# A change to a kernel

A Trainium2 kernel in Tile for eight cores. Each change is traced through the code before it is run; then its result is given, and at the end why.

## The inputs

From the reference program:

~~~python
kernel_name = 'mk_seq_preln_d1_jaxref_r4_40e712'
~~~

The reference program's inputs, by name, type and shape, before any split over the cores:

~~~text
L0_attn_x: bfloat16 [8, 512, 256]
L0_attn_ln1_w: bfloat16 [256]
L0_attn_ln1_b: bfloat16 [256]
L0_attn_q_w: bfloat16 [64, 256]
L0_attn_q_b: bfloat16 [64]
L0_attn_k_w: bfloat16 [64, 256]
L0_attn_k_b: bfloat16 [64]
L0_attn_v_w: bfloat16 [256, 256]
L0_attn_v_b: bfloat16 [256]
L0_attn_o_w: bfloat16 [256, 256]
L0_attn_o_b: bfloat16 [256]
L0_attn_ln2_w: bfloat16 [256]
L0_attn_ln2_b: bfloat16 [256]
L0_attn_f1_w: bfloat16 [1024, 256]
L0_attn_f1_b: bfloat16 [1024]
L0_attn_f2_w: bfloat16 [256, 1024]
L0_attn_f2_b: bfloat16 [256]
L0_ffn_W_fc: bfloat16 [1024, 256]
L0_ffn_ln_w: bfloat16 [1024]
L0_ffn_ln_b: bfloat16 [1024]
L0_ffn_W_proj: bfloat16 [256, 1024]
~~~

## The kernel

This version passes the check below.

~~~python
from contextlib import ExitStack
import concourse.bass as bass
import concourse.tile as tile
from concourse import mybir
from concourse.libnrt import get_dma_mask_from_physical, logical_to_physical_core_id
FP = mybir.dt.float32
BF = mybir.dt.bfloat16
ACT = mybir.ActivationFunctionType
ALU = mybir.AluOpType
AX = mybir.AxisListType
PSUM = bass.MemoryType.PSUM
GROUP = [list(range(8))]
EPS = 1e-5
XV = (0, 1, 2, 3)
EA_HI = 8576 / 2 ** 33
EA_LO = 1e-6 - EA_HI
CORES = ("core_a", "core_b", "hbm")
def input_shard_spec():
    return {
        "L0_attn_x": (CORES, None, None),
        "L0_attn_f1_w": (CORES, None),
        "L0_attn_f1_b": (CORES,),
        "L0_attn_f2_w": (None, CORES),
        "L0_ffn_W_fc": (CORES, None),
        "L0_ffn_W_proj": (None, CORES),
        "L0_ffn_ln_w": (CORES,),
        "L0_ffn_ln_b": (CORES,),
    }
def kernel(tc, ins, outs):
    nc = tc.nc
    with (
        tc.tile_pool(name="const", bufs=1) as cp,
        tc.tile_pool(name="work", bufs=2) as wp,
        tc.tile_pool(name="ptr", bufs=2, space=PSUM) as ptr,
        tc.tile_pool(name="pmm", bufs=5, space=PSUM) as pmm,
        tc.tile_pool(name="psm", bufs=1, space=PSUM) as psm,
    ):
        body(tc, nc, ins, outs, cp, wp, ptr, pmm, psm)
class InOrder:
    def __init__(self, tc, eng):
        self.tc, self.eng, self.last = tc, eng, None
    def pin(self, ins):
        if self.last is not None:
            self.tc.add_manual_dep(
                ins.ins, self.last.ins.name,
                mybir.DependencyInfo(mybir.DependencyClass.NoSync, mybir.DependencyReason.DATA),
                reason="keep_in_program_order",
            )
        self.last = ins
        return ins
    def __getattr__(self, name):
        f = getattr(self.eng, name)
        def call(*a, **k):
            return self.pin(f(*a, **k))
        return call
def body(tc, nc, ins, outs, cp, wp, ptr, pmm, psm):
    out = outs[0]
    x = ins["L0_attn_x"]
    g = lambda n: ins["L0_attn_" + n]
    V, S, G, T, Y = (InOrder(tc, e) for e in (nc.vector, nc.scalar, nc.gpsimd, nc.tensor, nc.sync))
    plan = []
    st8 = {}
    def at(t, fn, *a):
        plan.append((t, len(plan), fn, a))
    wones = cp.tile([128, 256], BF, name="wones")
    V.memset(wones[:], 1.0)
    obr = cp.tile([2, 257], BF, name="obr")
    epl = cp.tile([2, 128], BF, name="epl")
    ident = cp.tile([128, 128], BF, name="ident")
    G.memset(ident[:], 1.0)
    G.affine_select(out=ident[:], in_=ident[:], compare_op=ALU.is_equal, fill=0.0, base=0,
                    pattern=[[1, 128]], channel_multiplier=-1)
    nhalf = cp.tile([128, 4], FP, name="nhalf")
    V.memset(nhalf[:], -0.5)
    ones = wones
    onesf = cp.tile([128, 128], FP, name="onesf")
    V.memset(onesf[:], 1.0)
    vt = cp.tile([128, 4, 257], BF, name="vt")
    V.memset(vt[:, :, 256:257], 1.0)
    m2f = cp.tile([128, 261], FP, name="m2f")
    V.memset(m2f[:].bitcast(BF)[:, 512:514], 1.0)
    V.memset(epl[:], EA_LO)
    V.memset(epl[0:1, :], EA_HI)
    V.memset(obr[:, 256:257], 1.0)
    S.preload_act_table_set("natural_log_exp_and_others")
    xs = cp.tile([128, 4, 256], BF, name="xs")
    xsrc = x[0, :, :].rearrange("(c p) d -> p c d", p=128)
    ow = cp.tile([128, 2, 256], BF, name="ow")
    vw = cp.tile([128, 2, 256], BF, name="vw")
    qk = cp.tile([128, 256], BF, name="qk")
    f1n = cp.tile([128, 256], BF, name="f1n")
    f2n = cp.tile([128, 2, 128], BF, name="f2n")
    fpn = cp.tile([128, 2, 256], BF, name="fpn")
    f2br = cp.tile([128, 256], BF, name="f2br")
    va = cp.tile([128, 2], BF, name="va")
    lbrow = cp.tile([128, 256], BF, name="lbrow")
    vq = cp.tile([128, 1], BF, name="vq")
    vo = cp.tile([128, 2], BF, name="vo")
    vb = cp.tile([128, 5], BF, name="vb")
    vc = cp.tile([128, 2], BF, name="vc")
    def col(t, i, v, n, eng):
        eng.dma_start(t[:, i:i + n], v[:].rearrange("(k p) -> p k", k=n))
    with nc.allow_non_contiguous_dma(reason="vector columns"):
        Y.dma_start(xs[:, 0, :], xsrc[:, 0, :])
        Y.dma_start(qk[0:64, :], g("q_w")[:, :])
        Y.dma_start(qk[64:128, :], g("k_w")[:, :])
        Y.dma_start(lbrow[:], g("ln1_b")[:].unsqueeze(0).to_broadcast([128, 256]))
        Y.dma_start(ow[:], g("o_w")[:, :].rearrange("(k p) d -> p k d", p=128))
        Y.dma_start(vw[:], g("v_w")[:, :].rearrange("(k p) d -> p k d", p=128))
        Y.dma_start(xs[:, 1, :], xsrc[:, 1, :])
        Y.dma_start(f1n[:], g("f1_w")[:, :])
        Y.dma_start(f2n[:], g("f2_w")[:, :].rearrange("(k p) h -> p k h", p=128))
        col(vb, 0, g("ln2_w"), 2, Y)
        col(vb, 2, g("ln2_b"), 2, Y)
        col(vb, 4, g("f1_b"), 1, Y)
        Y.dma_start(obr[:, 0:256], g("o_b")[:].unsqueeze(0).to_broadcast([2, 256]))
        Y.dma_start(xs[:, 2:4, :], xsrc[:, 2:4, :])
        Y.dma_start(fpn[:, 0, :], ins["L0_ffn_W_fc"][:, :])
        Y.dma_start(fpn[:, 1, :].rearrange("p (k h) -> p k h", k=2),
                    ins["L0_ffn_W_proj"][:, :].rearrange("(k p) h -> p k h", p=128))
        col(vc, 0, ins["L0_ffn_ln_w"], 1, Y)
        col(vc, 1, ins["L0_ffn_ln_b"], 1, Y)
        Y.dma_start(f2br[:], g("f2_b")[:].unsqueeze(0).to_broadcast([128, 256]))
        col(va, 0, g("ln1_w"), 2, G)
        G.dma_start(vq[0:64, :], g("q_b")[:].unsqueeze(1))
        G.dma_start(vq[64:128, :], g("k_b")[:].unsqueeze(1))
    mask = cp.tile([128, 128], BF, name="mask")
    identf = cp.tile([128, 128], FP, name="identf")
    def mk_mask():
        G.affine_select(out=mask[:], in_=ones[:, 0:128], compare_op=ALU.is_ge, fill=0.0, base=0,
                        pattern=[[1, 128]], channel_multiplier=-1)
    gs = cp.tile([128, 2], FP, name="gs")
    gr = cp.tile([128, 8, 2], FP, name="gr")
    m1f = cp.tile([128, 257], FP, name="m1f")
    w12f = cp.tile([128, 8, 257], FP, name="w12f")
    w34f = cp.tile([128, 8, 261], FP, name="w34f")
    m1, w12, m2, w34 = (t[:].bitcast(BF) for t in (m1f, w12f, m2f, w34f))
    o = [cp.tile([128, 256], BF, name=f"o{c}") for c in range(4)]
    every = [cp.tile([128, 8, 256], BF, name=f"every{c}") for c in range(4)]
    vaf = cp.tile([128, 2], FP, name="vaf")
    uq = cp.tile([128, 1], FP, name="uq")
    uv = cp.tile([128, 2], FP, name="uv")
    uvb = cp.tile([128, 2], BF, name="uvb")
    vqf = cp.tile([128, 2], FP, name="vqf")
    vbf = cp.tile([128, 5], FP, name="vbf")
    vcf = cp.tile([128, 2], FP, name="vcf")
    qkT = cp.tile([128, 2, 128], BF, name="qkT")
    woT = cp.tile([128, 2, 256], BF, name="woT")
    wvo = cp.tile([128, 2, 256], BF, name="wvo")
    vbo = cp.tile([1, 256], BF, name="vbo")
    def four(shape, dt, nm, n=4):
        return [cp.tile(shape, dt, name=f"{nm}{c}") for c in range(n)]
    xn = four([128, 256], BF, "xn")
    y0 = four([128, 256], BF, "y0")
    xf = four([128, 256], BF, "xf")
    y1 = four([128, 256], FP, "y1")
    res = four([128, 256], FP, "res")
    hn = four([128, 256], BF, "hn")
    x1 = four([128, 256], FP, "x1")
    x1l = four([128, 256], FP, "x1l")
    zn = four([128, 256], BF, "zn")
    xnT = four([128, 2, 128], BF, "xnT")
    hnT = four([128, 2, 256], BF, "hnT", 2)
    znT = four([128, 2, 256], BF, "znT", 2)
    phq = four([64, 128], BF, "phq")
    phk = four([64, 128], BF, "phk")
    g1 = four([128, 8, 256], BF, "g1", 2)
    g2 = four([128, 8, 256], BF, "g2", 2)
    g2s = four([128, 8, 256], BF, "g2s", 2)
    mv0 = four([128, 2], FP, "mv0")
    mv1 = four([128, 2], FP, "mv1")
    mv2 = four([128, 2], FP, "mv2")
    tt = four([128, 4], FP, "tt")
    rs = four([128, 5], FP, "rs")
    csr = cp.tile([128, 256], FP, name="csr")
    lbr = cp.tile([128, 256], FP, name="lbr")
    with ExitStack() as stack:
        def enter():
            st8["cc"] = stack.enter_context(tc.collective(
                replica_groups=GROUP, sems=7,
                shared_outs=[gr[:], w12f[:], w34f[:]] + [e[:] for e in every]))
            for one in st8["cc"].barrier_signals:
                if one.engine == mybir.EngineType.Pool:
                    tc.add_manual_dep(one, G.last.ins.name,
                                      mybir.DependencyInfo(mybir.DependencyClass.NoSync, mybir.DependencyReason.DATA),
                                      reason="keep_in_program_order")
        def bcast(i, dst, src):
            cc = st8["cc"]
            inc = cc.remote_dma_broadcast_einops(dst, src, remote_sem=cc.sems[i], repeat="R p f -> S p R f")
            G.pin(cc.last_trigger)
            cc.wait_inc(cc.sems[i], inc, acquire=[dst])
        def lnexp(c, i):
            n = 2 if i == 0 else 1
            l = wp.tile([128, n], FP, name=f"lg{n}", bufs=4)
            S.activation(l[:], tt[c][:, i:i + n], ACT.Ln)
            S.activation(rs[c][:, i:i + n], l[:], ACT.Exp, scale=-0.5)
        def power(c, i):
            G.tensor_tensor(rs[c][:, i:i + 1], tt[c][:, i:i + 1], nhalf[:, 0:1], ALU.pow)
        def bn(src, nm, c):
            st = st8["bn", nm, c] = wp.tile([128, 6], FP, name="bn" + nm, bufs=4)
            V.bn_stats(st[:], src)
        def ag(mv, nm, c, i, m_=1.0, a_=EPS):
            V.bn_aggr(mv[:], st8["bn", nm, c][:])
            V.tensor_scalar(tt[c][:, i:i + 1], mv[:, 1:2], m_, a_, ALU.mult, ALU.add)
        def va_cast():
            V.tensor_copy(vaf[:], va[:])
        def dots_q():
            j = wp.tile([128, 256], BF, name="jq")
            V.scalar_tensor_tensor(j[:], qk[:], 1.0, lbrow[:], ALU.mult, ALU.mult, accum_out=uq[:])
        def vq_cast():
            V.tensor_tensor(vqf[:, 0:1], vq[:], uq[:], ALU.add)
            V.tensor_scalar(vqf[:, 1:2], vqf[:, 0:1], 1.0, None, ALU.add)
        def dots_v(k):
            j = wp.tile([128, 256], BF, name="jv")
            V.scalar_tensor_tensor(j[:], vw[:, k, :], 1.0, lbrow[:], ALU.mult, ALU.mult, accum_out=uv[:, k:k + 1])
        def uv_cast():
            V.tensor_tensor(uvb[:], vo[:], uv[:], ALU.add)
        def vb_cast():
            V.tensor_copy(vbf[:], vb[:])
        def vo_load():
            with nc.allow_non_contiguous_dma(reason="vector columns"):
                col(vo, 0, g("v_b"), 2, G)
        def tr2(src):
            p = ptr.tile([128, 2, 128], BF, name="p", tag="tr")
            for k in range(2):
                T.transpose(p[:, k, :], src(k), ident[:])
            return p
        def wo_t(k):
            st8["wo", k] = tr2(lambda m: ow[:, m, k * 128:(k + 1) * 128])
        def wo_e(k):
            S.copy(woT[:, k, :].rearrange("p (m f) -> p m f", m=2), st8["wo", k][:])
        def qk_t():
            st8["qk"] = tr2(lambda k: qk[:, k * 128:(k + 1) * 128])
        def qk_e():
            for k in range(2):
                S.activation(qkT[:, k, :], st8["qk"][:, k, :], ACT.Copy, scale=vaf[:, k:k + 1])
        def wvo_m():
            for d in range(2):
                p = st8["wvo", d] = pmm.tile([128, 256], FP, name="pw", tag="mm")
                for k in range(2):
                    T.matmul(p[:], vw[:, k, d * 128:(d + 1) * 128], woT[:, k, :], start=k == 0, stop=k == 1)
        def wvo_e(d):
            S.activation(wvo[:, d, :], st8["wvo", d][:], ACT.Copy, scale=vaf[:, d:d + 1])
        def vbo_m():
            pb = st8["vbo"] = psm.tile([1, 256], FP, name="pb", tag="sm")
            for k in range(2):
                T.matmul(pb[:], uvb[:, k:k + 1], woT[:, k, :], start=k == 0, stop=k == 1)
        def vbo_e():
            V.tensor_tensor(vbo[:], st8["vbo"][:], obr[0:1, 0:256], ALU.add)
        def bn0(c):
            bn(xs[:, c, :], "a", c)
        def ag0(c):
            ag(mv0[c], "a", c, 0, 1.0 + EPS, EPS * EPS)
        def ag0b(c):
            V.tensor_scalar(tt[c][:, 1:2], mv0[c][:, 1:2], EPS, None, ALU.add)
        def rho_(c):
            V.scalar_tensor_tensor(rs[c][:, 4:5], rs[c][:, 1:2], tt[c][:, 0:1], rs[c][:, 0:1], ALU.mult, ALU.mult)
        def xn_(c):
            V.tensor_scalar(xn[c][:], xs[:, c, :], mv0[c][:, 0:1], rs[c][:, 0:1], ALU.subtract, ALU.mult)
        def y0_(c):
            G.tensor_tensor(y0[c][:], xn[c][:], rs[c][:, 4:5].to_broadcast([128, 256]), ALU.mult)
        def xf_add(c):
            G.tensor_tensor(xf[c][:], xs[:, c, :], f2br[:], ALU.add)
        def xn_t(c):
            st8["xn", c] = tr2(lambda k: xn[c][:, k * 128:(k + 1) * 128])
        def xn_e(c):
            (V.tensor_copy if c in XV else S.copy)(xnT[c][:], st8["xn", c][:])
        def qk_m(c):
            pq = st8["pq", c] = pmm.tile([128, 128], FP, name="pq", tag="mm")
            for k in range(2):
                T.matmul(pq[:], qkT[:, k, :], xnT[c][:, k, :], start=k == 0, stop=k == 1)
        def exp_(c):
            pq = st8["pq", c]
            e = st8["e", c] = wp.tile([128, 128], BF, name="e", bufs=4)
            S.activation(e[:], pq[:], ACT.Exp, bias=vqf[:, 0:1])
            z = st8["z", c] = wp.tile([128, 128], BF, name="z", bufs=4)
            S.activation(z[:], pq[:], ACT.Identity, bias=vqf[:, 1:2])
        def phi_(c):
            e, z = st8["e", c], st8["z", c]
            V.scalar_tensor_tensor(phq[c][:], e[0:64, :], 1.0, z[0:64, :], ALU.min, ALU.max)
            V.scalar_tensor_tensor(phk[c][:], e[64:128, :], 1.0, z[64:128, :], ALU.min, ALU.max)
        def v_m(c):
            p = st8["pv", c] = pmm.tile([128, 256], FP, name="pv", tag="mm")
            for k in range(2):
                T.matmul(p[:], xnT[c][:, k, :], wvo[:, k, :], start=k == 0, stop=False)
            T.matmul(p[:], ones[0:1, 0:128], vbo[:], start=False, stop=True)
        def v_e(c):
            S.copy(vt[:, c, 0:256], st8["pv", c][:])
        def sc_m(c):
            ps = st8["psd", c] = pmm.tile([128, 128], FP, name="psd", tag="mm")
            T.matmul(ps[:], phk[c][:], phq[c][:], start=True, stop=True)
        def so_m(c):
            ps = st8["ps", c] = pmm.tile([128, 3, 128], FP, name="ps", tag="mm")
            for j in range(c):
                T.matmul(ps[:, j, :], phk[j][:], phq[c][:], start=True, stop=True)
        def sc_e(c):
            st8["sd", c] = wp.tile([128, 128], BF, name="scd", bufs=4)
            V.tensor_tensor(st8["sd", c][:], st8["psd", c][:], mask[:], ALU.mult)
        def so_e(c):
            st8["sc", c] = wp.tile([128, 3, 128], BF, name="sc", bufs=3)
            S.copy(st8["sc", c][:, 0:c, :], st8["ps", c][:, 0:c, :])
        def av_m(c):
            pa = st8["pa", c] = pmm.tile([128, 257], FP, name="pa", tag="mm")
            T.matmul(pa[:], epl[:], obr[:], start=True, stop=False)
            for j in range(c):
                T.matmul(pa[:], st8["sc", c][:, j, :], vt[:, j, :], start=False, stop=False)
            T.matmul(pa[:], st8["sd", c][:], vt[:, c, :], start=False, stop=True)
        def den_(c):
            pa = st8["pa", c]
            d = st8["den", c] = wp.tile([128, 2], FP, name="den", bufs=4)
            V.reciprocal(d[:, 1:2], pa[:, 256:257])
        def y1_(c):
            V.scalar_tensor_tensor(y1[c][:], st8["pa", c][:, 0:256], st8["den", c][:, 1:2], y0[c][:], ALU.mult, ALU.add)
        def bn1(c):
            bn(y1[c][:], "b", c)
        def ag1(c):
            ag(mv1[c], "b", c, 2)
        def res_(c):
            G.tensor_tensor(res[c][:], xf[c][:], y1[c][:], ALU.add)
        def hn_(c):
            V.tensor_scalar(hn[c][:], y1[c][:], mv1[c][:, 0:1], rs[c][:, 2:3], ALU.subtract, ALU.mult)
        def hn_t(c):
            st8["hn", c] = tr2(lambda k: hn[c][:, k * 128:(k + 1) * 128])
        def hn_e(c):
            S.copy(hnT[c // 2][:, :, (c % 2) * 128:(c % 2 + 1) * 128], st8["hn", c][:])
        def f1_t():
            st8["f1"] = tr2(lambda k: f1n[:, k * 128:(k + 1) * 128])
        def f1_e():
            u = st8["f1u"] = wp.tile([128, 2, 128], BF, name="f1u")
            S.copy(u[:], st8["f1"][:])
        def f1_s(k):
            G.tensor_tensor(m1[:, k * 128:(k + 1) * 128], st8["f1u"][:, k, :],
                            vb[:, k:k + 1].to_broadcast([128, 128]), ALU.mult)
        def f1_b():
            pb = st8["f1b"] = psm.tile([128, 1], FP, name="pb", tag="sm")
            for k in range(2):
                T.matmul(pb[:], st8["f1u"][:, k, :], vb[:, 2 + k:3 + k], start=k == 0, stop=k == 1)
        def f1_bv():
            V.tensor_tensor(m1f[:, 256:257], st8["f1b"][:], vbf[:, 4:5], ALU.add)
        def f2_t():
            st8["f2"] = tr2(lambda m: f2n[:, m, :])
        def f2_e():
            S.copy(m1[:, 256:512].rearrange("p (m f) -> p m f", m=2), st8["f2"][:])
        def gamma_sum():
            for i in range(2):
                j = wp.tile([128, 256], BF, name="junk")
                S.activation(j[:], fpn[:, i, :], ACT.Abs, accum_out=gs[:, i:i + 1])
        def q_g():
            gt = st8["gt"] = wp.tile([128, 2], FP, name="gt")
            V.tensor_reduce(gt[:], gr[:].rearrange("p r a -> p a r"), axis=AX.X, op=ALU.add)
        def q_gm():
            gt = st8["gt"]
            pg = st8["pg"] = psm.tile([128, 2], FP, name="pg", tag="sm")
            T.matmul(pg[:], onesf[:], gt[:], start=True, stop=True)
        def q_th():
            pg = st8["pg"]
            th = st8["th"] = wp.tile([128, 2, 2], FP, name="th")
            n = 0.5 / (1024 * 256)
            V.tensor_scalar(th[:, 0, :], pg[:], n, 0.5e-6, ALU.mult, ALU.add)
            V.tensor_scalar(th[:, 1, :], pg[:], -n, -0.5e-6, ALU.mult, ALU.add)
        def q_a(i):
            a = st8["qa", i] = wp.tile([128, 256], BF, name="qa")
            G.tensor_scalar(a[:], fpn[:, i, :], st8["th"][:, 1, i:i + 1], None, ALU.is_lt)
        def q_s(i):
            q = st8["qs", i] = wp.tile([128, 256], BF, name="qs")
            V.scalar_tensor_tensor(q[:], fpn[:, i, :], st8["th"][:, 0, i:i + 1], st8["qa", i][:], ALU.is_gt, ALU.subtract)
        def q_t(i):
            st8["qt", i] = tr2(lambda k: st8["qs", i][:, k * 128:(k + 1) * 128])
        def q_e0():
            S.copy(m2[:, 0:256].rearrange("p (m f) -> p m f", m=2), st8["qt", 0][:])
        def q_e1():
            pu = st8["pu"] = wp.tile([128, 2, 128], BF, name="pu")
            S.copy(pu[:], st8["qt", 1][:])
        def q_e2():
            G.tensor_tensor(m2[:, 256:512].rearrange("p (m f) -> p m f", m=2), st8["pu"][:],
                            vc[:, 0:1].unsqueeze(2).to_broadcast([128, 2, 128]), ALU.mult)
        def q_c():
            pc = st8["pc"] = psm.tile([128, 2, 2], FP, name="pc", tag="sm")
            for m in range(2):
                T.matmul(pc[:, m, :], st8["pu"][:, m, :], vc[:], start=True, stop=True)
        def q_cv():
            V.tensor_copy(m2f[:, 257:261], st8["pc"][:].rearrange("p a b -> p (a b)"))
        def identf_():
            V.tensor_copy(identf[:], ident[:])
        def rows_v():
            ct = st8["ct"] = wp.tile([128, 4], FP, name="ct")
            V.tensor_reduce(ct[:], w34f[:, :, 257:261].rearrange("p r a -> p a r"), axis=AX.X, op=ALU.add)
        def rows_m():
            ct = st8["ct"]
            pr = st8["pr"] = psm.tile([128, 2, 2, 128], FP, name="pr", tag="sm")
            for t in range(2):
                for m in range(2):
                    T.matmul(pr[:, t, m, :], ct[:, 2 * m + t:2 * m + t + 1].to_broadcast([128, 128]), identf[:],
                             start=True, stop=True)
        def rows_e():
            S.copy(csr[:], st8["pr"][:, 0, :, :].rearrange("p a b -> p (a b)"))
            S.copy(lbr[:], st8["pr"][:, 1, :, :].rearrange("p a b -> p (a b)"))
        def f1_up(h, b):
            p = st8["pf", h, b] = pmm.tile([128, 256], FP, name="pf", tag="mm")
            for k in range(2):
                T.matmul(p[:], w12[:, b, k * 128:(k + 1) * 128], hnT[h][:, k, :], start=k == 0, stop=k == 1)
        def g1_(h, b):
            S.activation(g1[h][:, b, :], st8["pf", h, b][:], ACT.Gelu, bias=w12f[:, b, 256:257])
        def f1_down(c, b):
            h, cs = c // 2, slice((c % 2) * 128, (c % 2 + 1) * 128)
            if b == 0:
                st8["pd", c] = pmm.tile([128, 256], FP, name="pf2", tag="mm")
            T.matmul(st8["pd", c][:], g1[h][:, b, cs], w12[:, b, 256:512], start=b == 0, stop=b == 7)
        def x1_(c):
            V.tensor_tensor(x1[c][:], st8["pd", c][:], res[c][:], ALU.add)
        def bn2(c):
            bn(x1[c][:], "c", c)
        def ag2(c):
            ag(mv2[c], "c", c, 3)
        def zn_(c):
            V.tensor_scalar(zn[c][:], x1[c][:], mv2[c][:, 0:1], rs[c][:, 3:4], ALU.subtract, ALU.mult)
        def zn_t(c):
            st8["zn", c] = tr2(lambda k: zn[c][:, k * 128:(k + 1) * 128])
        def zn_e(c):
            V.tensor_copy(znT[c // 2][:, :, (c % 2) * 128:(c % 2 + 1) * 128], st8["zn", c][:])
        def lb_add(c):
            G.tensor_tensor(x1l[c][:], x1[c][:], lbr[:], ALU.add)
        def f2_up(h, b):
            p = st8["pg2", h, b] = pmm.tile([128, 2, 256], FP, name="pg2", tag="mm")
            for bb in range(2):
                for k in range(2):
                    T.matmul(p[:, bb, :], w34[:, b + bb, k * 128:(k + 1) * 128], znT[h][:, k, :], start=k == 0, stop=k == 1)
        def g2_(h, b):
            S.activation(g2[h][:, b:b + 2, :], st8["pg2", h, b][:], ACT.Gelu)
        def sq(h, b):
            V.tensor_tensor(g2s[h][:, b:b + 2, :], g2[h][:, b:b + 2, :], g2[h][:, b:b + 2, :], ALU.mult)
        def sums(c, b):
            h, cs = c // 2, slice((c % 2) * 128, (c % 2 + 1) * 128)
            if b == 0:
                st8["psq", c] = psm.tile([128, 1], FP, name="psq", tag="sm")
            T.matmul(st8["psq", c][:], g2s[h][:, b, cs], ones[:, 0:1], start=b == 0, stop=b == 7)
        def f2_down(c, b):
            h, cs = c // 2, slice((c % 2) * 128, (c % 2 + 1) * 128)
            if b == 0:
                st8["pp", c] = pmm.tile([128, 257], FP, name="pp", tag="mm")
            T.matmul(st8["pp", c][:], g2[h][:, b, cs], w34[:, b, 256:513], start=b == 0, stop=b == 7)
        def var_(c):
            psq = st8["psq", c]
            q2 = st8["q2", c] = wp.tile([128, 4], FP, name="q2", bufs=4)
            V.tensor_scalar(q2[:, 3:4], st8["pp", c][:, 256:257], -1.0 / 1024, None, ALU.mult)
            V.tensor_tensor(q2[:, 0:1], q2[:, 3:4], q2[:, 3:4], ALU.mult)
            V.scalar_tensor_tensor(q2[:, 1:2], psq[:], 1.0 / 1024, q2[:, 0:1], ALU.mult, ALU.subtract)
            V.tensor_scalar(q2[:, 2:3], q2[:, 1:2], 0.0, EPS, ALU.max, ALU.add)
        def vp_(c):
            q2 = st8["q2", c]
            rr = st8["rr", c] = wp.tile([128, 2], FP, name="rr", bufs=4)
            if c < 2:
                G.tensor_tensor(rr[:, 0:1], q2[:, 2:3], nhalf[:, 0:1], ALU.pow)
            else:
                S.activation(rr[:, 1:2], q2[:, 2:3], ACT.Ln)
                S.activation(rr[:, 0:1], rr[:, 1:2], ACT.Exp, scale=-0.5)
        def o_(c):
            t = wp.tile([128, 256], FP, name="t")
            V.scalar_tensor_tensor(t[:], csr[:], st8["q2", c][:, 3:4], st8["pp", c][:, 0:256], ALU.mult, ALU.add)
            V.scalar_tensor_tensor(o[c][:], t[:], st8["rr", c][:, 0:1], x1l[c][:], ALU.mult, ALU.add)
        def ln_load():
            S.preload_act_table_set("natural_log_exp_and_others")
        def gelu_load():
            S.preload_act_table_set("gelu_and_others")
        def tail():
            cc = st8["cc"]
            for arm in tc.SwitchCoreId([mybir.EngineType.Pool, mybir.EngineType.SP], n=128):
                rank = arm.logical % 8
                if rank:
                    to = logical_to_physical_core_id(arm.logical - rank)
                    mask_ = get_dma_mask_from_physical(int(arm), to)
                    for c in range(4):
                        cc.remote_dma(every[c][:, rank, :], o[c][:], remote_sem=cc.sems[3 + c], pid=to % 8,
                                      routing_id=arm.pa.rid, dma_engine_mask=mask_)
                else:
                    inc = 0
                    for r in range(1, 8):
                        frm = logical_to_physical_core_id(arm.logical + r)
                        inc += get_dma_mask_from_physical(frm, int(arm)).bit_count()
                    rows4 = [slice(c * 128, (c + 1) * 128) for c in range(4)]
                    for c in range(4):
                        nc.sync.dma_start(out[0, rows4[c], :], o[c][:])
                    for c in range(4):
                        rows_ = rows4[c]
                        cc.wait_inc(cc.sems[3 + c], inc, acquire=[every[c][:]])
                        nc.sync.dma_start(out[1:8, rows_, :].rearrange("r p d -> p r d"), every[c][:, 1:8, :])
        at(3.6, wo_t, 0)
        at(3.65, wo_t, 1)
        at(3.9, wo_e, 0)
        at(3.9, wo_e, 1)
        at(3.95, wvo_m)
        at(3.0, va_cast)
        at(3.2, dots_q)
        at(3.9, vq_cast)
        at(3.85, dots_v, 0)
        at(3.86, dots_v, 1)
        at(3.95, uv_cast)
        at(3.3, qk_t)
        at(3.6, qk_e)
        at(4.0, vbo_m)
        at(4.25, wvo_e, 0)
        at(4.26, wvo_e, 1)
        at(4.3, vbo_e)
        at(2.9, mk_mask)
        at(2.85, vo_load)
        LAG = 1.2
        for c in range(4):
            u = LAG * c
            at(2.2 + u, bn0, c)
            at(2.5 + u, ag0, c)
            at(2.6 + u, ag0b, c)
            at(3.0 + u, lnexp, c, 0)
            at(3.4 + u, xn_, c)
            at(3.8 + u, xn_t, c)
            at(4.2 + u, xn_e, c)
            at(4.6 + u, qk_m, c)
            at(4.8 + u, v_m, c)
            at(4.95 + u, exp_, c)
            at(5.3 + u, v_e, c)
            at(5.35 + u, phi_, c)
            at(5.35 + u, rho_, c)
            at(5.4 + u, y0_, c)
            at(5.75 + u, sc_m, c)
            at(6.0 + u, sc_e, c)
            if c:
                at(5.8 + u, so_m, c)
                at(6.1 + u, so_e, c)
            at(6.4 + u, av_m, c)
            at(6.8 + u, den_, c)
            at(7.0 + u, y1_, c)
            at(7.4 + u, bn1, c)
            at(7.7 + u, ag1, c)
            at(7.5 + u, xf_add, c)
            at(8.0 + u, lnexp if c < 2 else power, c, 2)
            at(8.1 + u, res_, c)
            at(8.6 + u, hn_, c)
            at(9.0 + u, hn_t, c)
            at(9.3 + u, hn_e, c)
        at(5.6, f1_t)
        at(5.65, f2_t)
        at(5.9, f1_e)
        at(6.1, f2_e)
        at(6.2, vb_cast)
        at(6.3, f1_s, 0)
        at(6.35, f1_s, 1)
        at(6.4, f1_b)
        at(6.45, f1_bv)
        at(6.7, bcast, 1, w12f[:], m1f[:])
        at(6.9, gamma_sum)
        at(7.8, bcast, 0, gr[:], gs[:])
        at(12.0, q_g)
        at(12.2, q_gm)
        at(12.4, q_th)
        for i in range(2):
            at(12.5 + 0.6 * i, q_a, i)
            at(12.7 + 0.6 * i, q_s, i)
            at(13.6 + 0.2 * i, q_t, i)
        at(13.9, q_e0)
        at(14.1, q_e1)
        at(14.2, q_e2)
        at(14.3, q_c)
        at(14.4, q_cv)
        at(14.8, bcast, 2, w34f[:], m2f[:])
        for b in range(8):
            for h in range(2):
                at(11.0 + 0.35 * b + 3 * h, f1_up, h, b)
                at(11.3 + 0.35 * b + 3 * h, g1_, h, b)
        for c in range(4):
            u = (c % 2) * 1.1 + (c // 2) * 2.6
            for b in range(8):
                at(16.8 + u + 0.01 * b, f1_down, c, b)
            at(17.9 + u, x1_, c)
            at(18.2 + u, bn2, c)
            at(18.5 + u, ag2, c)
            at(18.7 + u, power, c, 3)
            at(19.3 + u, zn_, c)
            at(19.8 + u, zn_t, c)
            at(20.1 + u, zn_e, c)
        at(15.0, identf_)
        at(19.8, rows_v)
        at(19.85, rows_m)
        at(20.2, rows_e)
        for c in range(4):
            at(21.0 + c, lb_add, c)
        for h in range(2):
            for b in range(0, 8, 2):
                at(21.5 + 0.3 * b + 2.6 * h, f2_up, h, b)
                at(21.8 + 0.3 * b + 2.6 * h, g2_, h, b)
                at(22.0 + 0.3 * b + 2.6 * h, sq, h, b)
        for c in range(4):
            u = 1.5 * c
            for b in range(8):
                at(26.9 + u + 0.01 * b, sums, c, b)
                at(27.0 + u + 0.01 * b, f2_down, c, b)
            at(28.0 + u, var_, c)
            at(28.1 + u, vp_, c)
            at(28.2 + u, o_, c)
        at(30.5, ln_load)
        at(10.0, gelu_load)
        at(99.0, tail)
        at(4.0, enter)
        for _, _, fn, a in sorted(plan, key=lambda e: e[:2]):
            fn(*a)
~~~

## The check

Each version is built for the chip and then run in the instruction-level simulator with its race detector on. The run must end, and the outputs must be finite and agree with the reference within bounds. A version can fail by a data race, a semaphore race, a deadlock, NaN or inf, wrong values, a read of memory that it has not written, or a refusal by the build. The simulator fills memory that was never written with NaN and refuses most reads of bytes that still belong to an earlier tile. Tile gives a tile its slot at its first write; tiles of one tag take their slots in the order in which the code first writes them, while other ready work may be reordered; a deadlock over slots is found when the kernel is built. The race detector takes semaphore waits and drains, with what follows from them, as order. Queue order serves between TensorE's matmuls and transposes, except in the row-tile case below; on another engine it does not order a compute instruction's write after an earlier compute instruction's read, whatever the distance. It also counts as data races, when nothing orders them, two engines on one PSUM bank and 32-partition quadrant, reads included; two matmuls from different row tiles of one tiling mode into one bank and quadrant; and two Pool instructions in which different Q7 cores both read or both write the same 16 partitions, the cores being counted from each operand's start partition. A wait on an engine's compute instruction covers its earlier compute instructions. Most reads of SBUF or PSUM bytes last written under another tensor's name are refused, padding included.

## Change 1, to the kernel above

~~~diff
--- before.py
+++ after.py
@@ -77,8 +77,10 @@
     V.memset(onesf[:], 1.0)
     vt = cp.tile([128, 4, 257], BF, name="vt")
     V.memset(vt[:, :, 256:257], 1.0)
-    m2f = cp.tile([128, 261], FP, name="m2f")
-    V.memset(m2f[:].bitcast(BF)[:, 512:514], 1.0)
+    m2f = cp.tile([128, 260], FP, name="m2f")
+    epsc = cp.tile([128, 2], FP, name="epsc")
+    V.memset(epsc[:, 0:1], EPS)
+    V.memset(epsc[:, 1:2], EPS * EPS)
     V.memset(epl[:], EA_LO)
     V.memset(epl[0:1, :], EA_HI)
     V.memset(obr[:, 256:257], 1.0)
@@ -125,7 +127,6 @@
         G.dma_start(vq[0:64, :], g("q_b")[:].unsqueeze(1))
         G.dma_start(vq[64:128, :], g("k_b")[:].unsqueeze(1))
     mask = cp.tile([128, 128], BF, name="mask")
-    identf = cp.tile([128, 128], FP, name="identf")
     def mk_mask():
         G.affine_select(out=mask[:], in_=ones[:, 0:128], compare_op=ALU.is_ge, fill=0.0, base=0,
                         pattern=[[1, 128]], channel_multiplier=-1)
@@ -133,7 +134,7 @@
     gr = cp.tile([128, 8, 2], FP, name="gr")
     m1f = cp.tile([128, 257], FP, name="m1f")
     w12f = cp.tile([128, 8, 257], FP, name="w12f")
-    w34f = cp.tile([128, 8, 261], FP, name="w34f")
+    w34f = cp.tile([128, 8, 260], FP, name="w34f")
     m1, w12, m2, w34 = (t[:].bitcast(BF) for t in (m1f, w12f, m2f, w34f))
     o = [cp.tile([128, 256], BF, name=f"o{c}") for c in range(4)]
     every = [cp.tile([128, 8, 256], BF, name=f"every{c}") for c in range(4)]
@@ -170,7 +171,6 @@
     mv0 = four([128, 2], FP, "mv0")
     mv1 = four([128, 2], FP, "mv1")
     mv2 = four([128, 2], FP, "mv2")
-    tt = four([128, 4], FP, "tt")
     rs = four([128, 5], FP, "rs")
     csr = cp.tile([128, 256], FP, name="csr")
     lbr = cp.tile([128, 256], FP, name="lbr")
@@ -189,19 +189,27 @@
             inc = cc.remote_dma_broadcast_einops(dst, src, remote_sem=cc.sems[i], repeat="R p f -> S p R f")
             G.pin(cc.last_trigger)
             cc.wait_inc(cc.sems[i], inc, acquire=[dst])
-        def lnexp(c, i):
-            n = 2 if i == 0 else 1
-            l = wp.tile([128, n], FP, name=f"lg{n}", bufs=4)
-            S.activation(l[:], tt[c][:, i:i + n], ACT.Ln)
-            S.activation(rs[c][:, i:i + n], l[:], ACT.Exp, scale=-0.5)
-        def power(c, i):
-            G.tensor_tensor(rs[c][:, i:i + 1], tt[c][:, i:i + 1], nhalf[:, 0:1], ALU.pow)
+        def ln0_(c):
+            l = st8["l0", c] = wp.tile([128, 3], FP, name="l0", bufs=4)
+            S.activation(l[:, 0:1], mv0[c][:, 1:2], ACT.Ln, scale=1.0 + EPS, bias=epsc[:, 1:2])
+            S.activation(l[:, 1:2], mv0[c][:, 1:2], ACT.Ln, bias=epsc[:, 0:1])
+            S.activation(rs[c][:, 0:1], l[:, 0:1], ACT.Exp, scale=-0.5)
+        def lsub(c):
+            l = st8["l0", c]
+            G.tensor_tensor(l[:, 2:3], l[:, 0:1], l[:, 1:2], ALU.subtract)
+        def rho_(c):
+            S.activation(rs[c][:, 4:5], st8["l0", c][:, 2:3], ACT.Exp, scale=0.5)
+        def lnexp(c, mv, i):
+            l = wp.tile([128, 1], FP, name="lg", bufs=4)
+            S.activation(l[:], mv[:, 1:2], ACT.Ln, bias=epsc[:, 0:1])
+            S.activation(rs[c][:, i:i + 1], l[:], ACT.Exp, scale=-0.5)
+        def power(c, mv, i):
+            G.tensor_scalar(rs[c][:, i:i + 1], mv[:, 1:2], EPS, -0.5, ALU.add, ALU.pow)
         def bn(src, nm, c):
             st = st8["bn", nm, c] = wp.tile([128, 6], FP, name="bn" + nm, bufs=4)
             V.bn_stats(st[:], src)
-        def ag(mv, nm, c, i, m_=1.0, a_=EPS):
+        def ag(mv, nm, c):
             V.bn_aggr(mv[:], st8["bn", nm, c][:])
-            V.tensor_scalar(tt[c][:, i:i + 1], mv[:, 1:2], m_, a_, ALU.mult, ALU.add)
         def va_cast():
             V.tensor_copy(vaf[:], va[:])
         def dots_q():
@@ -250,11 +258,7 @@
         def bn0(c):
             bn(xs[:, c, :], "a", c)
         def ag0(c):
-            ag(mv0[c], "a", c, 0, 1.0 + EPS, EPS * EPS)
-        def ag0b(c):
-            V.tensor_scalar(tt[c][:, 1:2], mv0[c][:, 1:2], EPS, None, ALU.add)
-        def rho_(c):
-            V.scalar_tensor_tensor(rs[c][:, 4:5], rs[c][:, 1:2], tt[c][:, 0:1], rs[c][:, 0:1], ALU.mult, ALU.mult)
+            ag(mv0[c], "a", c)
         def xn_(c):
             V.tensor_scalar(xn[c][:], xs[:, c, :], mv0[c][:, 0:1], rs[c][:, 0:1], ALU.subtract, ALU.mult)
         def y0_(c):
@@ -314,7 +318,7 @@
         def bn1(c):
             bn(y1[c][:], "b", c)
         def ag1(c):
-            ag(mv1[c], "b", c, 2)
+            ag(mv1[c], "b", c)
         def res_(c):
             G.tensor_tensor(res[c][:], xf[c][:], y1[c][:], ALU.add)
         def hn_(c):
@@ -379,19 +383,21 @@
             for m in range(2):
                 T.matmul(pc[:, m, :], st8["pu"][:, m, :], vc[:], start=True, stop=True)
         def q_cv():
-            V.tensor_copy(m2f[:, 257:261], st8["pc"][:].rearrange("p a b -> p (a b)"))
-        def identf_():
-            V.tensor_copy(identf[:], ident[:])
+            V.tensor_copy(m2f[:, 256:260], st8["pc"][:].rearrange("p a b -> p (a b)"))
         def rows_v():
-            ct = st8["ct"] = wp.tile([128, 4], FP, name="ct")
-            V.tensor_reduce(ct[:], w34f[:, :, 257:261].rearrange("p r a -> p a r"), axis=AX.X, op=ALU.add)
+            ct = wp.tile([128, 4], FP, name="ct")
+            V.tensor_reduce(ct[:], w34f[:, :, 256:260].rearrange("p r a -> p a r"), axis=AX.X, op=ALU.add)
+            cb = st8["cb"] = wp.tile([128, 2, 4], BF, name="cb")
+            V.tensor_copy(cb[:, 0, :], ct[:])
+            V.tensor_tensor(cb[:, 1, :], ct[:], cb[:, 0, :], ALU.subtract)
         def rows_m():
-            ct = st8["ct"]
+            cb = st8["cb"]
             pr = st8["pr"] = psm.tile([128, 2, 2, 128], FP, name="pr", tag="sm")
             for t in range(2):
                 for m in range(2):
-                    T.matmul(pr[:, t, m, :], ct[:, 2 * m + t:2 * m + t + 1].to_broadcast([128, 128]), identf[:],
-                             start=True, stop=True)
+                    for i in range(2):
+                        T.matmul(pr[:, t, m, :], cb[:, i, 2 * m + t:2 * m + t + 1].to_broadcast([128, 128]), ident[:],
+                                 start=i == 0, stop=i == 1)
         def rows_e():
             S.copy(csr[:], st8["pr"][:, 0, :, :].rearrange("p a b -> p (a b)"))
             S.copy(lbr[:], st8["pr"][:, 1, :, :].rearrange("p a b -> p (a b)"))
@@ -411,7 +417,7 @@
         def bn2(c):
             bn(x1[c][:], "c", c)
         def ag2(c):
-            ag(mv2[c], "c", c, 3)
+            ag(mv2[c], "c", c)
         def zn_(c):
             V.tensor_scalar(zn[c][:], x1[c][:], mv2[c][:, 0:1], rs[c][:, 3:4], ALU.subtract, ALU.mult)
         def zn_t(c):
@@ -432,44 +438,48 @@
         def sums(c, b):
             h, cs = c // 2, slice((c % 2) * 128, (c % 2 + 1) * 128)
             if b == 0:
-                st8["psq", c] = psm.tile([128, 1], FP, name="psq", tag="sm")
-            T.matmul(st8["psq", c][:], g2s[h][:, b, cs], ones[:, 0:1], start=b == 0, stop=b == 7)
+                st8["psq", c] = psm.tile([128, 2], FP, name="psq", tag="sm")
+            T.matmul(st8["psq", c][:, 0:1], g2[h][:, b, cs], ones[:, 0:1], start=b == 0, stop=b == 7)
+            T.matmul(st8["psq", c][:, 1:2], g2s[h][:, b, cs], ones[:, 0:1], start=b == 0, stop=b == 7)
         def f2_down(c, b):
             h, cs = c // 2, slice((c % 2) * 128, (c % 2 + 1) * 128)
             if b == 0:
-                st8["pp", c] = pmm.tile([128, 257], FP, name="pp", tag="mm")
-            T.matmul(st8["pp", c][:], g2[h][:, b, cs], w34[:, b, 256:513], start=b == 0, stop=b == 7)
+                st8["pp", c] = pmm.tile([128, 256], FP, name="pp", tag="mm")
+            T.matmul(st8["pp", c][:], g2[h][:, b, cs], w34[:, b, 256:512], start=b == 0, stop=b == 7)
         def var_(c):
-            psq = st8["psq", c]
-            q2 = st8["q2", c] = wp.tile([128, 4], FP, name="q2", bufs=4)
-            V.tensor_scalar(q2[:, 3:4], st8["pp", c][:, 256:257], -1.0 / 1024, None, ALU.mult)
-            V.tensor_tensor(q2[:, 0:1], q2[:, 3:4], q2[:, 3:4], ALU.mult)
-            V.scalar_tensor_tensor(q2[:, 1:2], psq[:], 1.0 / 1024, q2[:, 0:1], ALU.mult, ALU.subtract)
-            V.tensor_scalar(q2[:, 2:3], q2[:, 1:2], 0.0, EPS, ALU.max, ALU.add)
+            q2 = st8["q2", c] = wp.tile([128, 6], FP, name="q2", bufs=4)
+            V.tensor_scalar(q2[:, 0:2], st8["psq", c][:], 1.0 / 1024, None, ALU.mult)
+            V.scalar_tensor_tensor(q2[:, 2:3], q2[:, 0:1], q2[:, 0:1], q2[:, 1:2], ALU.mult, ALU.subtract)
+            V.tensor_scalar(q2[:, 3:4], q2[:, 2:3], 0.0, -1.0, ALU.min, ALU.mult)
         def vp_(c):
             q2 = st8["q2", c]
             rr = st8["rr", c] = wp.tile([128, 2], FP, name="rr", bufs=4)
             if c < 2:
-                G.tensor_tensor(rr[:, 0:1], q2[:, 2:3], nhalf[:, 0:1], ALU.pow)
+                G.tensor_scalar(rr[:, 0:1], q2[:, 3:4], EPS, -0.5, ALU.add, ALU.pow)
             else:
-                S.activation(rr[:, 1:2], q2[:, 2:3], ACT.Ln)
+                S.activation(rr[:, 1:2], q2[:, 3:4], ACT.Ln, bias=epsc[:, 0:1])
                 S.activation(rr[:, 0:1], rr[:, 1:2], ACT.Exp, scale=-0.5)
+        def u_(c):
+            q2, rr = st8["q2", c], st8["rr", c]
+            V.tensor_scalar(q2[:, 4:5], q2[:, 0:1], rr[:, 0:1], -1.0, ALU.mult, ALU.mult)
+            u = st8["u", c] = wp.tile([128, 256], FP, name="u", bufs=4)
+            V.scalar_tensor_tensor(u[:], csr[:], q2[:, 4:5], x1l[c][:], ALU.mult, ALU.add)
         def o_(c):
-            t = wp.tile([128, 256], FP, name="t")
-            V.scalar_tensor_tensor(t[:], csr[:], st8["q2", c][:, 3:4], st8["pp", c][:, 0:256], ALU.mult, ALU.add)
-            V.scalar_tensor_tensor(o[c][:], t[:], st8["rr", c][:, 0:1], x1l[c][:], ALU.mult, ALU.add)
+            V.scalar_tensor_tensor(o[c][:], st8["pp", c][:], st8["rr", c][:, 0:1], st8["u", c][:], ALU.mult, ALU.add)
+            st8.setdefault("oc", []).append(c)
         def ln_load():
             S.preload_act_table_set("natural_log_exp_and_others")
         def gelu_load():
             S.preload_act_table_set("gelu_and_others")
         def tail():
             cc = st8["cc"]
+            oc = st8["oc"]
             for arm in tc.SwitchCoreId([mybir.EngineType.Pool, mybir.EngineType.SP], n=128):
                 rank = arm.logical % 8
                 if rank:
                     to = logical_to_physical_core_id(arm.logical - rank)
                     mask_ = get_dma_mask_from_physical(int(arm), to)
-                    for c in range(4):
+                    for c in oc:
                         cc.remote_dma(every[c][:, rank, :], o[c][:], remote_sem=cc.sems[3 + c], pid=to % 8,
                                       routing_id=arm.pa.rid, dma_engine_mask=mask_)
                 else:
@@ -477,13 +487,13 @@
                     for r in range(1, 8):
                         frm = logical_to_physical_core_id(arm.logical + r)
                         inc += get_dma_mask_from_physical(frm, int(arm)).bit_count()
-                    rows4 = [slice(c * 128, (c + 1) * 128) for c in range(4)]
-                    for c in range(4):
-                        nc.sync.dma_start(out[0, rows4[c], :], o[c][:])
-                    for c in range(4):
-                        rows_ = rows4[c]
-                        cc.wait_inc(cc.sems[3 + c], inc, acquire=[every[c][:]])
-                        nc.sync.dma_start(out[1:8, rows_, :].rearrange("r p d -> p r d"), every[c][:, 1:8, :])
+                    for pair in (oc[0:2], oc[2:4]):
+                        for c in pair:
+                            nc.sync.dma_start(out[0, c * 128:(c + 1) * 128, :], o[c][:])
+                        for c in pair:
+                            rows_ = slice(c * 128, (c + 1) * 128)
+                            cc.wait_inc(cc.sems[3 + c], inc, acquire=[every[c][:]])
+                            nc.sync.dma_start(out[1:8, rows_, :].rearrange("r p d -> p r d"), every[c][:, 1:8, :])
         at(3.6, wo_t, 0)
         at(3.65, wo_t, 1)
         at(3.9, wo_e, 0)
@@ -508,8 +518,8 @@
             u = LAG * c
             at(2.2 + u, bn0, c)
             at(2.5 + u, ag0, c)
-            at(2.6 + u, ag0b, c)
-            at(3.0 + u, lnexp, c, 0)
+            at(3.0 + u, ln0_, c)
+            at(3.1 + u, lsub, c)
             at(3.4 + u, xn_, c)
             at(3.8 + u, xn_t, c)
             at(4.2 + u, xn_e, c)
@@ -531,7 +541,7 @@
             at(7.4 + u, bn1, c)
             at(7.7 + u, ag1, c)
             at(7.5 + u, xf_add, c)
-            at(8.0 + u, lnexp if c < 2 else power, c, 2)
+            at(8.0 + u, lnexp if c < 2 else power, c, mv1[c], 2)
             at(8.1 + u, res_, c)
             at(8.6 + u, hn_, c)
             at(9.0 + u, hn_t, c)
@@ -572,11 +582,10 @@
             at(17.9 + u, x1_, c)
             at(18.2 + u, bn2, c)
             at(18.5 + u, ag2, c)
-            at(18.7 + u, power, c, 3)
+            at(18.7 + u, power, c, mv2[c], 3)
             at(19.3 + u, zn_, c)
             at(19.8 + u, zn_t, c)
             at(20.1 + u, zn_e, c)
-        at(15.0, identf_)
         at(19.8, rows_v)
         at(19.85, rows_m)
         at(20.2, rows_e)
@@ -594,6 +603,7 @@
                 at(27.0 + u + 0.01 * b, f2_down, c, b)
             at(28.0 + u, var_, c)
             at(28.1 + u, vp_, c)
+            at(28.15 + u, u_, c)
             at(28.2 + u, o_, c)
         at(30.5, ln_load)
         at(10.0, gelu_load)
~~~

### Trace

1. Hunks in order.
- Constants: `m2f` 261→260 columns, its ones memset gone; new `epsc` [128,2]; `identf` gone; `w34f` 261→260.
- `tt` gone; `lnexp`, `power`, `rho_` rewritten; new `ln0_`, `lsub` with tile `l0` [128,3], bufs 4; tag `lg`; `ag` loses its affine.
- `q_cv`, `rows_v`, `rows_m`: columns 256:260, bf16 pair `cb`, bf16 `ident` matmuls in PSUM tag "sm".
- `sums`: `psq` [128,1]→[128,2], two matmuls per b; `f2_down`: `pp` 257→256.
- `var_`, `vp_`, new `u_`, `o_`: `q2` [128,6], tile `u`, `oc` list.
- `tail`: loops over `oc`, stores in pairs. Plan entries to match.

2. Broadcast shape. `m2f` has 260 fp32 columns, 520 bf16. `m2[:, 0:256]` fills floats 0..127, `m2[:, 256:512]` floats 128..255, and `m2f[:, 256:260]` takes `pc`, 2×2=4 values. All 260 columns are written before `bcast, 2` at 14.8. The receiver `w34f` is [128,8,260], and `rows_v` reads 256:260, `f2_down` reads bf16 256:512. The old ones column at bf16 512 has no reader left. The layout is consistent.

3. `epsc`: `V.memset(epsc[:, 0:1], EPS)` and column 1 with EPS² = 1e-10, normal in fp32. Both are written at the start. They are [128,1] pointer biases, legal for ACTIVATE. The Ln input is var·(1+EPS)+EPS² for column 0 and var+EPS for column 1, both positive.

4. Does the new rho equal the old? Old: t1^-0.5 · t0 · t0^-0.5 = (t0/t1)^0.5. New: exp(0.5·(ln t0 − ln t1)), the same. `lsub` writes l[:,2:3] on Pool after `ln0_`, and `rho_` on ScalarE reads it; `y0_` reads `rs[:, 4:5]` at 5.4, after 5.35. Column `rs[:, 1:2]` is no longer written, and no reader remains. Four `l0` tiles for bufs=4 need no reuse.

5. Can the extra Pool hop close a cycle? ScalarE for c=0: `ln0_` 3.0, Pool `lsub` 3.1, ScalarE `rho_` 5.35. For c=3: 6.6, 6.7, 8.95. Each dependency points to an earlier plan entry, and the pins follow plan order, so no cycle arises from them. `bcast, 1` at 6.7 needs `f1_s` at 6.35 and `f1_bv` at 6.45, also earlier.

6. Tables. `gelu_load` is at 10.0; the last `rho_` is at 8.95 and the last ScalarE `lnexp` (c=1) at 9.2. `vp_` for c=2 is at 31.1, after `ln_load` 30.5; c=0 and 1 use Pool. The right set is active in each case.

7. Pool `G.tensor_scalar(..., EPS, -0.5, ALU.add, ALU.pow)` reads SBUF only. The passing kernel already issues pow and tensor_scalar on this engine separately; the pages do not list their combination, so legality is taken as likely. The formula (var+EPS)^-0.5 is the old one.

8. `rows_m`: for each (t,m), i=0 with start and i=1 without, back to back into one 128-column slice of one bank. Does the next group's start harm the previous? It clears bits over the bank, but the previous group has already finished both matmuls, and data is not cleared. (0,0): write hi, add lo; (0,1): clear, write, add; (1,1): likewise. The result at column j is cb_hi[j]+cb_lo[j], since a broadcast stationary against `ident` picks row j. Good to about 16 bits of mantissa.

9. `sums`, another place with two groups in one bank. The lines are
`T.matmul(st8["psq", c][:, 0:1], g2[h][:, b, cs], ones[:, 0:1], start=b == 0, stop=b == 7)`
`T.matmul(st8["psq", c][:, 1:2], g2s[h][:, b, cs], ones[:, 0:1], start=b == 0, stop=b == 7)`.
Are both groups open together? Yes: they alternate for b=0..7, and the tile [128,2] is 8 bytes in one bank over all four quadrants. The Trainium skill's PSUM page states that a start matmul clears the written bits of the whole 2 KiB bank on the quadrants written, not the data, and that a later matmul without it overwrites where the bit is clear.

10. By hand, c=0.
- b=0, column 0, start: bits of the bank cleared, column 0 = S0, bit 0 set.
- b=0, column 1, start: bits of the bank cleared again, so bit 0 is now clear; column 1 = Q0, bit 1 set.
- b=1, column 0, no start: bit 0 clear, so column 0 = S1, overwriting S0; bit 0 set.
- b=1, column 1: bit 1 set, Q0+Q1.
- b=4: both bits set, column 0 = S1+…+S4, column 1 = Q0+…+Q4.
- b=7: column 0 = S1+…+S7, column 1 = Q0+…+Q7.
S0, the sum over core 0's 128 hidden units, is lost. TensorE order is program order here through `T`, so this holds on every schedule, and for all four c.

11. Could something restore S0? `f2_down` writes `pp` under tag "mm", a different bank, so it does not touch these bits; the old ones column that summed g2 there is gone. `var_` reads `psq` and divides by 1024. Nothing closes the suspicion.

12. Size of the error. The mean becomes (S1+…+S7)/1024, about 7/8 of the true mean. GELU outputs have a positive mean, of the same order as their spread (pre-activations are ternary sums over 256 normalised inputs, so roughly ReLU-like: mean about 0.4σ, spread about 0.58σ). The mean error is near 0.05σ, or about 0.09 of the spread. It is multiplied by `csr`, a sum of 1024 ternary weights, whose size is like that of the normalised product itself. So outputs shift by several percent of the FFN term, which is far from rounding. The variance E2 − mean² is too large, finite and positive; the clamp `min 0, mult -1` gives var, so no NaN.

13. The remaining places. `u_`: −mean·rr into q2[:,4:5], then csr·that + x1l; `o_` adds pp·rr: algebra right given a right mean. `csr` and `x1l` are ready at 20.2 and 21..24. `oc` is [0,1,2,3] by plan order. `tail` stores rows 0,1, waits on sems 3,4, then 2,3 with 5,6; sending ranks do not wait on the root's stores, so no hang. "sm" slot: `sums` c=1 at 28.4 follows `var_` c=0 at 28.0, which is the last reader of `psq`.

14. Weighing. Build and ordering look sound, with the pow tensor_scalar on Pool a small risk of refusal. On a chip the loss of S0 is certain on every schedule, raises no error, and leaves finite outputs off by several percent. The forecast is wrong values in the final comparison.

Verdict before the run: it gives wrong values (chance of passing: 4 in 100).

### Result

The version was refused by the build.

~~~text
AssertionError: tensor_scalar on nc.gpsimd: op0=add and op1=pow must each be one of bypass, add, subtract, mult, max, min, is_equal, is_gt, is_ge, is_le, is_lt, the Pool engine's TENSOR_SCALAR op set (neuron-cc: NCC_IXCG966 "Instruction engine check failed (Pool)"; a bit-vector op pair is a Vector-engine-only form there, NCC_IBIR766). not_equal and the bit-vector ops run on nc.vector.tensor_scalar; divide, pow, mod and abs_max on neither engine's tensor_scalar
~~~

## Trying a fix

The message refuses `tensor_scalar` on `nc.gpsimd` with op0=add and op1=pow, since pow is not in Pool's TENSOR_SCALAR set. Step 7 took that pair as likely legal. Change 1 dropped `tt` with its added EPS and brought the pair into `power` and, for c < 2, into `vp_`; the message names no line, and both must go. A repair that keeps the power on Pool must supply var+EPS and raise it by an op Pool takes. The kernel that passed used `G.tensor_tensor` with `nhalf` for the pow, so an add into a spare column (`rs` column 1, `rr` column 1) followed by that form suffices and leaves VectorE alone. Steps 9 and 10 also hold: the second start in `psq` loses S0. Running the column 0 group to its end before column 1 starts keeps both sums.

~~~diff
--- before.py
+++ after.py
@@ -205,5 +205,6 @@
             S.activation(rs[c][:, i:i + 1], l[:], ACT.Exp, scale=-0.5)
         def power(c, mv, i):
-            G.tensor_scalar(rs[c][:, i:i + 1], mv[:, 1:2], EPS, -0.5, ALU.add, ALU.pow)
+            G.tensor_scalar(rs[c][:, 1:2], mv[:, 1:2], EPS, None, ALU.add)
+            G.tensor_tensor(rs[c][:, i:i + 1], rs[c][:, 1:2], nhalf[:, 0:1], ALU.pow)
         def bn(src, nm, c):
             st = st8["bn", nm, c] = wp.tile([128, 6], FP, name="bn" + nm, bufs=4)
@@ -440,6 +441,7 @@
             if b == 0:
                 st8["psq", c] = psm.tile([128, 2], FP, name="psq", tag="sm")
-            T.matmul(st8["psq", c][:, 0:1], g2[h][:, b, cs], ones[:, 0:1], start=b == 0, stop=b == 7)
-            T.matmul(st8["psq", c][:, 1:2], g2s[h][:, b, cs], ones[:, 0:1], start=b == 0, stop=b == 7)
+            for s in (2 * b, 2 * b + 1):
+                i, k = divmod(s, 8)
+                T.matmul(st8["psq", c][:, i:i + 1], (g2, g2s)[i][h][:, k, cs], ones[:, 0:1], start=k == 0, stop=k == 7)
         def f2_down(c, b):
             h, cs = c // 2, slice((c % 2) * 128, (c % 2 + 1) * 128)
@@ -456,5 +458,6 @@
             rr = st8["rr", c] = wp.tile([128, 2], FP, name="rr", bufs=4)
             if c < 2:
-                G.tensor_scalar(rr[:, 0:1], q2[:, 3:4], EPS, -0.5, ALU.add, ALU.pow)
+                G.tensor_scalar(rr[:, 1:2], q2[:, 3:4], EPS, None, ALU.add)
+                G.tensor_tensor(rr[:, 0:1], rr[:, 1:2], nhalf[:, 0:1], ALU.pow)
             else:
                 S.activation(rr[:, 1:2], q2[:, 3:4], ACT.Ln, bias=epsc[:, 0:1])
~~~

Pool now gets only a single add and the proven tensor pow. In `sums`, calls b=0..3 complete column 0 and b=4..7 complete column 1, so the second start clears bits of a finished sum and not its data. The last `sq` of h=1 stands at 26.4, before the first `sums` at 26.9, so every operand is already written in the plan. No tile or bank is added. The remaining risk is a fault elsewhere in the change that the refusal hid. Chance of passing: 84 in 100.

The patched version passed the check.

The pass confirms that an add followed by `G.tensor_tensor` with `nhalf` is accepted, and that with the `psq` groups in sequence the outputs agree. The patch, which was not run on a chip, cures the fault and keeps the change; it gives up the single Pool instruction in `power` and `vp_`. The regrouping in `sums` was never run alone, so its need rests on the PSUM rule. No other printed call holds the refused pair.

## Why change 1 failed

The rule comes from the message: each op of a Pool `tensor_scalar` must be in that instruction's own set, and `add` is in it, so `pow` alone breaks it. Before the change, EPS was added on VectorE and Pool met `pow` only inside `tensor_tensor`, a different instruction; that split protected these lines.

On a chip. The build refuses this version, so no program exists and nothing reaches a chip.

The trace in hindsight. Step 7 went wrong. It quoted the faulty call, noted that the passing kernel "already issues pow and tensor_scalar on this engine separately", and took their combination as likely legal. Acceptance of an op in `tensor_tensor` says nothing about `tensor_scalar`, so the step should have stayed open.

The printed code held a warning: a whole tile, `nhalf`, was filled with -0.5 only to feed `tensor_tensor`, though an immediate would have been simpler, and the change left that tile without a reader. Every Pool `tensor_scalar` in the passing kernel is `q_a`, with `ALU.is_lt`.

Step 14 then ranked the refusal as a small risk behind a numerical fault, although a build check is met first.

Steps 9 and 10 hold by the PSUM rule, but the refused version never reached the simulator, and the patched version no longer interleaves the groups, so no run shows the loss of S0.

To carry over. When a change adds a Pool `tensor_scalar` or moves an op into one, check each of its ops against that instruction's own op set; acceptance in another instruction, such as `pow` in `tensor_tensor`, does not carry over.
